# Graph layer: adjacency build, attention mixing, graph convolutions, eight-expert feed-forward

A Trainium2 kernel in raw Bass, and a series of changes to it. Each change is traced through the code, then its result is given.

The kernel sorts edges into records, scatters them to DRAM from GpSimd and loads them back as `recL`; attention mixing runs before the adjacency build, and graph products and an eight-expert feed-forward follow it. For each of 25 tiles DVE builds one-hot blocks in `bc` (two halves of `HT`) and `br` (slots 2 and 3 of `ADJ`), weighting some blocks itself, and ACT scales the other `bc` blocks in place by `recL`. PE multiplies 25 block pairs into PSUM banks 0 to 6, ACT copies each bank into `ADJ` slot 0 or 1, and SP stores the slot to `adj_dram`. `s_hot` announces built one-hots, `s_wgt` scaled blocks, `s_bmm` matmuls, `s_bev` copied banks and `s_ast` stores. `PARTS` splits a tile into blocks 0 to 7, 8 to 15 and 16 to 24, so that the engines can work on different parts.

## The inputs

The reference program's inputs, by name, type and shape:

~~~text
x: float32 [3125, 256]
src: int32 [53125]
dst: int32 [53125]
edge_weight: float32 [53125]
L0_gnn_W0: float32 [128, 256]
L0_gnn_b0: float32 [128]
L0_gnn_W1: float32 [128, 128]
L0_gnn_b1: float32 [128]
L0_mix_wq: float32 [256, 256]
L0_mix_wk: float32 [256, 256]
L0_mix_wv: float32 [256, 256]
L0_mix_wo: float32 [256, 256]
L0_mix_bo: float32 [256]
L0_mix_ln_k_g: float32 [64]
L0_mix_ln_k_b: float32 [64]
L0_mix_ln_v_g: float32 [64]
L0_mix_ln_v_b: float32 [64]
L0_ffn_gate_w: float32 [256, 8]
L0_ffn_gate_b: float32 [8]
L0_ffn_w1: float32 [8, 256, 1024]
L0_ffn_b1: float32 [8, 1024]
L0_ffn_w2: float32 [8, 1024, 256]
L0_ffn_b2: float32 [8, 256]
~~~

## The kernel

This version passes the check below. Parts that the changes do not touch are left out, as marked.

~~~python
from contextlib import ExitStack, contextmanager
import concourse.bass as bass
from concourse import mybir
from concourse.alu_op_type import AluOpType as ALU
F32 = mybir.dt.float32
BF16 = mybir.dt.bfloat16
F16 = mybir.dt.float16
I32 = mybir.dt.int32
ACT = mybir.ActivationFunctionType
AX_X = mybir.AxisListType.X
ds = bass.ds
N = 3125
E = 53125
D = 256
H = 128
P = 128
NT = 25
NE = 8
CAPX = 489
XS = 512
F = 1024
NH = 8
HD = 64
FMAX = 3.4028234663852886e38
LAST = N - (NT - 1) * P
NP = NT * P
NR = 25
NG = NT * NR
CAP = P
EP = 125
ET = E // EP
B5 = 5
NB = ET // B5
OHW = NG
MAGIC = float(1.5 * 2 ** 23)
CHUNK = 391
EPS = 1e-5
NWL = 18
NTR = 24
PARTS = ((0, 8, 0, 2), (8, 16, 2, 4), (16, NR, 4, 7))
DW = 2
SLOTS = 5
def ge(eng, semaphore, value):
    if not isinstance(value, int) or value > 0:
        eng.wait_ge(semaphore, value)
def tiles(eng, step):
    for j in range(SLOTS):
        step(j, j)
    with eng.Fori(1, NT // SLOTS) as i:
        for s in range(SLOTS):
            step(i * SLOTS + s, s)
def tiles_ahead(eng, ahead, step):
    ahead(0, 0)
    for j in range(SLOTS):
        ahead(j + 1, (j + 1) % SLOTS)
        step(j, j)
    with eng.Fori(1, NT // SLOTS - 1) as i:
        for s in range(SLOTS):
            ahead(i * SLOTS + s + 1, (s + 1) % SLOTS)
            step(i * SLOTS + s, s)
    for s in range(SLOTS):
        j = NT - SLOTS + s
        if j + 1 < NT:
            ahead(j + 1, (s + 1) % SLOTS)
        step(j, s)
def straight_ahead(ahead, step):
    ahead(0, 0)
    for j in range(NT):
        if j + 1 < NT:
            ahead(j + 1, (j + 1) % SLOTS)
        step(j, j % SLOTS)
def graph_program(nc, a, out):
    ctx = ExitStack()
    with ctx:
        def sb(name, shape, dt=F32):
            return ctx.enter_context(nc.sbuf_tensor(name, shape, dt))
        def sem(name):
            return ctx.enter_context(nc.semaphore(name))
        def dram(name, shape, dt=F32):
            return nc.dram_tensor(name, shape, dt, kind="Internal").ap()
# ... lines 81 to 85 left out
        XN = sb("XN", [P, NT, D])
        HT = sb("HT", [P, 2, NP])
        ADJ = sb("ADJ", [P, SLOTS, NP])
        P01 = sb("P01", [P, NT, D])
        Y = sb("Y", [P, NT, H])
# ... lines 91 to 147 left out
        gate_b = rows[:, D + H:D + H + NE]
        vg_r = rows[:, 2 * D + NE:2 * D + NE + HD]
        vb_r = rows[:, 2 * D + NE + HD:2 * D + NE + 2 * HD]
        cols = sb("cols", [P, 4])
        gvb = sb("gvb", [P, 2, HD])
        hm = sb("hm", [P, 2, NH])
        KC = adjf[:, 0:NT * 512].rearrange("p (t n) -> p t n", t=NT)
        sq = adjf[:, NT * 512:NT * 512 + SLOTS * 512].rearrange("p (s n) -> p s n", s=SLOTS)
        hvar = sb("hvar", [P, NT * NH])
        hrs = sb("hrs", [P, NT * NH])
        hta = adjf[:, NT * 512 + SLOTS * 512:NT * 512 + SLOTS * 512 + NT * NH]
        khat = sq
        kvp = sb("kvp", [P, 2, P])
        kvc = sb("kvc", [P, 2, 4])
        M = sb("M", [P, 2, D])
        bc = [HT[:, k, :].rearrange("p (g n) -> p g n", g=NR) for k in range(2)]
        br = [ADJ[:, 2 + k, :].rearrange("p (g n) -> p g n", g=NR) for k in range(2)]
        nmx = sb("nmx", [P, SLOTS])
        rsum = sb("rsum", [P, SLOTS])
        rrec = sb("rrec", [P, SLOTS])
        LG = yf[:, 0:NT * NE].rearrange("p (t e) -> p t e", e=NE)
        OH8 = yf[:, NT * NE:2 * NT * NE].rearrange("p (t e) -> p t e", e=NE)
        ta8 = kvp[:, :, :].rearrange("p a b -> p (a b)")[:, 0:NT * NE].rearrange("p (t e) -> p t e", e=NE)
        tb8 = M[:, 0, 0:NT * NE].rearrange("p (t e) -> p t e", e=NE)
        tc8 = M[:, 1, 0:NT * NE].rearrange("p (t e) -> p t e", e=NE)
        rt = yf[:, 2 * NT * NE:3 * NT * NE].rearrange("p (a t) -> p a t", t=NT)
        sidx = sb("sidx", [P, NT], I32)
        gidx = sb("gidx", [P, NT], I32)
        kp = sb("kp", [P, NT])
        w1s = adjf[:, 0:4096].rearrange("p (s c f) -> p s c f", s=2, c=2)
        w2s = adjf[:, 4096:8192].rearrange("p (s c f) -> p s c f", s=2, c=8)
        xbs = adjf[:, 8192:10240].rearrange("p (s c f) -> p s c f", s=2, c=4)
# ... lines 180 to 183 left out
        G = P01
# ... lines 185 to 196 left out
        ps = ctx.enter_context(nc.psum_tensor("ps", [P, 8, 512], F32))
        s_edge = sem("s_edge")
        s_x = sem("s_x")
        s_zero = sem("s_zero")
        s_recz = sem("s_recz")
        s_const = sem("s_const")
        s_constv = sem("s_constv")
        s_dve = sem("s_dve")
        s_oh = sem("s_oh")
        s_rank = sem("s_rank")
        s_rankrd = sem("s_rankrd")
        s_idx = sem("s_idx")
        s_rec = sem("s_rec")
        s_prep = sem("s_prep")
        s_scat = [sem(f"s_scat{i}") for i in range(2)]
        s_recl = sem("s_recl")
        s_hot = sem("s_hot")
        s_wgt = sem("s_wgt")
        s_tail = sem("s_tail")
        s_bmm = sem("s_bmm")
        s_bev = sem("s_bev")
        s_ast = [sem(f"s_ast{i}") for i in range(2)]
        s_ald = [sem(f"s_ald{i}") for i in range(SLOTS)]
        s_stage = sem("s_stage")
        s_xn = sem("s_xn")
        s_stats = sem("s_stats")
        s_var = sem("s_var")
        s_root = sem("s_root")
        s_carry = sem("s_carry")
        s_tile = sem("s_tile")
        s_acc = sem("s_acc")
        s_w = sem("s_w")
        s_wt = sem("s_wt")
        s_wtv = sem("s_wtv")
# ... lines 231 to 296 left out
        def more_rounds(eng):
            count = eng.value_load(rounds[0:1, 0:1], min_val=1, max_val=E // CAP + 1)
            with eng.If(count > 1):
                with eng.Fori(1, count) as k:
                    yield k
        block = ctx.enter_context(nc.Block())
        @block.sync
        def _(sp):
# ... lines 305 to 319 left out
            sp.wait_ge(s_zero, 3)
            sp.dma_start(rec_dram.rearrange("(s g) f -> s (g f)", g=NG), zeros).then_inc(s_recz, 16)
            sp.dma_start(X1[:, 0:NT - 1, :], a["x"][0:(NT - 1) * P, :].rearrange("(j p) d -> p j d", p=P)).then_inc(s_x, 16)
            sp.wait_ge(s_const, 6)
# ... lines 324 to 327 left out
            sp.wait_ge(s_scat[1], 16 * B5 * (NB // 2))
            sp.dma_start(recL.rearrange("p g f -> p (g f)"), rec_dram.rearrange("(s g) f -> s (g f)", g=NG)).then_inc(s_recl, 16)
            def store(j, slot):
                sp.wait_ge(s_bev, 7 * (j + 1))
                sp.dma_start(adj_dram[ds(j, 1), :, :].rearrange("a p n -> p (a n)"), ADJ[:, slot, :]).then_inc(s_ast[slot], 16)
            with sp.Fori(0, NT // 2) as i:
                store(i * 2, 0)
                store(i * 2 + 1, 1)
            store(NT - 1, 0)
            sp.wait_ge(s_ast[0], 16 * (NT // 2 + 1))
            sp.wait_ge(s_ast[1], 16 * (NT // 2))
            sp.wait_ge(s_rounds, 1)
            with more_rounds(sp) as k:
                sp.wait_ge(m_zero, k)
                sp.dma_start(rec_dram.rearrange("(s g) f -> s (g f)", g=NG), zeros).then_inc(m_clear, 16)
                sp.wait_ge(m_scat, 16 * ET)
                sp.dma_start(recL.rearrange("p g f -> p (g f)"), rec_dram.rearrange("(s g) f -> s (g f)", g=NG)).then_inc(m_recl, 16)
                with sp.Fori(0, NT) as j:
                    tile = k * NT + j - NT
                    sp.dma_start(ADJ[:, 0, :], adj_dram[ds(j, 1), :, :].rearrange("a p n -> p (a n)")).then_inc(m_load, 16)
                    sp.wait_ge(m_add, tile * NR + NR)
                    sp.dma_start(adj_dram[ds(j, 1), :, :].rearrange("a p n -> p (a n)"), ADJ[:, 0, :]).then_inc(m_store, 16)
                    sp.wait_ge(m_store, tile * 16 + 16)
                    sp.sem_inc(m_carry, 1)
            for half in range(2):
                def load(j, slot, first):
                    if not (first and half == 0):
                        sp.wait_ge(s_tile, half * NT + j - SLOTS + 1)
                    sp.dma_start(ADJ[:, slot, 0:4 * CHUNK],
                                 adj_dram[ds(j, 1), :, half * 4 * CHUNK:(half + 1) * 4 * CHUNK].rearrange("a p n -> p (a n)")).then_inc(s_ald[slot], 16)
                for j in range(SLOTS):
                    load(j, j, True)
# ... lines 360 to 362 left out
            for l in (0, 1):
                def load(j, slot):
                    if l == 0:
                        if isinstance(j, int):
# ... lines 367 to 369 left out
                    else:
                        if isinstance(j, int):
                            sp.wait_ge(s_zt[0], NT - SLOTS + 1 + j)
                        else:
                            sp.wait_ge(s_zt[1], j - SLOTS + 1)
                    sp.dma_start(ADJ[:, slot, 0:8 * CHUNK], adj_dram[ds(j, 1), :, 0:8 * CHUNK].rearrange("a p n -> p (a n)")).then_inc(s_ald[slot], 16)
                tiles(sp, load)
            sp.wait_ge(s_zt[1], NT)
            sp.dma_start(b2_b, a["L0_ffn_b2"].rearrange("e d -> (e d)").partition_broadcast(P)).then_inc(s_b2, 16)
            def weights(e, s):
                sp.dma_start(w1s[:, s, :, :], a["L0_ffn_w1"][ds(e, 1), :, :].rearrange("a (c p) f -> p (a c) f", p=P)).then_inc(s_wl[s], 16)
                sp.dma_start(w2s[:, s, :, :], a["L0_ffn_w2"][ds(e, 1), :, :].rearrange("a (c p) f -> p (a c) f", p=P)).then_inc(s_wl[s], 16)
            def tokens(e, s):
                sp.dma_start(xbs[:, s, :, :], xbuf_dram[ds(e * XS, XS), :].rearrange("(c p) f -> p c f", p=P)).then_inc(s_wl[s], 16)
            def ystore(e, s):
                sp.wait_ge(s_yv, 4 * (e + 1))
                sp.dma_start(ybuf_dram[ds(e * XS, XS), :].rearrange("(c p) f -> p c f", p=P), ybs[:, s, :, :]).then_inc(s_yst[s], 16)
# ... lines 387 to 411 left out
        def _(gp):
# ... lines 413 to 427 left out
            def scatter(b, q):
# ... lines 429 to 433 left out
                for i in range(B5):
                    gp.indirect_dma_start(rec_dram[:, :], bass.IndirectOffsetOnAxis(ap=idx5[:, q, i:i + 1], axis=0),
                                          rec5[:, q, i, :], None, bounds_check=CAP * NG - 1, oob_is_err=False).then_inc(s_scat[q], 16)
            scatter(0, 0)
            with gp.Fori(0, NB // 2) as m:
                scatter(m * 2 + 1, 1)
                scatter(m * 2 + 2, 0)
            gp.wait_ge(s_ast[0], 16 * (NT // 2 + 1))
            gp.wait_ge(s_ast[1], 16 * (NT // 2))
            gp.wait_ge(s_rounds, 1)
            with more_rounds(gp) as k:
# ... lines 445 to 449 left out
                with gp.Fori(0, NB) as b:
# ... lines 451 to 455 left out
                    for i in range(B5):
                        gp.indirect_dma_start(rec_dram[:, :], bass.IndirectOffsetOnAxis(ap=idx5[:, 0, i:i + 1], axis=0),
                                              rec5[:, 0, i, :], None, bounds_check=CAP * NG - 1, oob_is_err=False).then_inc(m_scat, 16)
                    gp.wait_ge(m_scat, b * (16 * B5) + 16 * B5)
                    gp.wait_ge(m_own, batch + 1)
# ... lines 461 to 465 left out
            for j in range(NT):
                n = P if j < NT - 1 else LAST
                gp.indirect_dma_start(xbuf_dram[:, :], bass.IndirectOffsetOnAxis(ap=sidx[0:n, j:j + 1], axis=0),
                                      XN[0:n, j, :], None, bounds_check=NE * XS - 1, oob_is_err=False).then_inc(s_disp, 16)
            for s in range(2):
                gp.wait_ge(s_yst[s], 16 * NE // 2)
# ... lines 472 to 476 left out
        def _(act):
            act.wait_ge(s_prep, 1)
            def batch(b, q, first):
                if not first:
                    act.wait_ge(s_scat[q], 16 * B5 * ((b - q) // 2) if isinstance(b, int) else first_wait(b, q))
                nc.scalar.copy(rec5[:, q, :, :], rec[:, ds(b * B5, B5), :]).then_inc(s_rec, 1)
            batch(0, 0, True)
            batch(1, 1, True)
            batch(2, 0, False)
            with act.Fori(1, NB // 2) as m:
                for k, q in ((1, 1), (2, 0)):
                    act.wait_ge(s_scat[q], (m + (1 if q == 0 else 0)) * (16 * B5))
                    nc.scalar.copy(rec5[:, q, :, :], rec[:, ds((m * 2 + k) * B5, B5), :]).then_inc(s_rec, 1)
            act.wait_ge(s_var, 1)
            nc.scalar.activation(lnr[:, :], lnb[:, :], ACT.Sqrt).then_inc(s_root, 1)
            def kv(j, s):
                act.wait_ge(phase["mixa", "prod"], j + 1)
                bank = ps[:, 5 + s % 3, :]
                nc.scalar.copy(KC[:, ds(j, 1), :].rearrange("p a d -> p (a d)"), bank)
                ge(act, s_hred, j - SLOTS + 1)
                nc.scalar.activation(sq[:, s, :], bank, ACT.Square).then_inc(s_sq, 1)
            act.wait_ge(s_recz, 16)
            act.wait_ge(s_xz, 64)
            tiles(act, kv)
            act.wait_ge(s_hvar, 1)
            nc.scalar.activation(hrs[:, :], hvar[:, :], ACT.Sqrt).then_inc(s_hroot, 1)
            def weigh(j, k, c):
                g0, g1 = PARTS[c][0:2]
                act.wait_ge(s_hot, (j * len(PARTS) + c) * 2 + 1)
                act.sem_inc(m_carry, 1)
                for g in range(g0 + DW, g1):
                    nc.scalar.activation(bc[k][:, g, :], bc[k][:, g, :], ACT.Copy, scale=recL[:, ds(j * NR + g, 1), 2]).then_inc(s_wgt, 1)
            def evac(j, slot, c, first):
                if c == 0 and not first:
                    act.wait_ge(s_ast[slot], (j - slot) * 8)
                for q in range(*PARTS[c][2:4]):
                    w = min(4, NR - 4 * q)
                    act.wait_ge(s_bmm, j * NR + 4 * q + w)
                    dst = ADJ[:, slot, :].rearrange("p (r g) -> p r g", g=NR)[:, :, 4 * q:4 * q + w]
                    nc.scalar.copy(dst, ps[:, q, 0:w * P].rearrange("p (g r) -> p r g", r=P)).then_inc(s_bev, 1)
            def both(j, slot, first):
                for c in range(len(PARTS)):
                    if not (isinstance(j, int) and j == NT - 1):
                        weigh(j + 1, 1 - slot, c)
                    evac(j, slot, c, first)
            for c in range(len(PARTS)):
                weigh(0, 0, c)
            both(0, 0, True)
            both(1, 1, True)
            with act.Fori(1, NT // 2) as i:
                both(i * 2, 0, False)
                both(i * 2 + 1, 1, False)
            both(NT - 1, 0, False)
            act.wait_ge(s_xn, NT)
            for half in range(2):
                def st(j, slot, first):
                    if not (first and half == 0):
                        act.wait_ge(s_tile, half * NT + j - SLOTS + 1)
                    nc.scalar.copy(stage[:, slot, :], XN[:, ds(j, 1), :].rearrange("p a d -> p (a d)")).then_inc(s_stage, 1)
                for j in range(SLOTS):
                    st(j, j, True)
                with act.Fori(1, NT // SLOTS) as i:
                    for j in range(SLOTS):
                        st(i * SLOTS + j, j, False)
                act.wait_ge(s_tile, (half + 1) * NT)
                for dd in range(2):
                    for q in range(4):
                        c = (half * 4 + q) * CHUNK
                        nc.scalar.copy(HT[:, dd, c:c + CHUNK], ps[:, dd * 4 + q, 0:CHUNK]).then_inc(s_acc, 1)
            def tanh(l):
                def step(j, s):
                    act.wait_ge(s_sum[l], j + 1)
                    t = P01[:, ds(j, 1), l * H:(l + 1) * H].rearrange("p a d -> p (a d)")
                    nc.scalar.activation(t, t, ACT.Tanh).then_inc(s_tanh[l], 1)
                return step
            def tanh0(j, s):
                act.wait_ge(s_sum[0], j + 1)
                nc.scalar.activation(work[:, s, 0:H], work[:, s, 0:H], ACT.Tanh).then_inc(s_tanh[0], 1)
            for l in (0, 1):
                def st(j, s):
                    if l == 0:
                        if isinstance(j, int):
                            act.wait_ge(phase["hn", "turned"], NT)
                            act.wait_ge(phase["hn", "read"], NT)
                        else:
                            act.wait_ge(s_zt[0], j - SLOTS + 1)
                        nc.scalar.copy(stage[:, s, 0:H], Y[:, ds(j, 1), :].rearrange("p a d -> p (a d)")).then_inc(s_stage, 1)
                    else:
                        if isinstance(j, int):
                            act.wait_ge(phase["sm0", "turned"], NT)
                            act.wait_ge(s_sm[0], NT)
                        else:
                            act.wait_ge(s_zt[1], j - SLOTS + 1)
                        nc.scalar.copy(stage[:, s, 0:H], P01[:, ds(j, 1), 0:H].rearrange("p a d -> p (a d)")).then_inc(s_stage, 1)
# ... lines 571 to 578 left out
                for q in range(8):
                    c = q * CHUNK
                    if l == 0:
                        nc.scalar.activation(HT[:, 0, c:c + CHUNK], ps[:, q, 0:CHUNK], ACT.Identity, bias=cols[:, 0:1]).then_inc(s_z[l], 1)
                    else:
                        nc.scalar.copy(HT[:, 0, c:c + CHUNK], ps[:, q, 0:CHUNK]).then_inc(s_z[l], 1)
                def ex(j, s):
                    act.wait_ge(s_nm[l], j + 1)
                    ge(act, s_sm[0] if l == 0 else s_sum[1], j - SLOTS + 1)
                    nc.scalar.activation(work[:, s, 0:H], ps[:, s % 3, 0:H], ACT.Exp, bias=nmx[:, s:s + 1],
                                         accum_out=rsum[:, s:s + 1]).then_inc(s_ex[l], 1)
# ... lines 590 to 597 left out
            def rows_out(e, s):
                for c in range(2):
                    act.wait_ge(s_xbt, 2 * e + c + 1)
                    nc.scalar.copy(xbT[:, s, c, :], ps[:, c, :]).then_inc(s_xbv, 1)
            def hidden(e):
                for f in range(8):
                    act.wait_ge(s_hid, 8 * e + f + 1)
                    if f == 0:
                        ge(act, s_y, 4 * e)
                    nc.scalar.activation(hmT[:, f, 0:CAPX], ps[:, 2 + f % 3, 0:CAPX], ACT.Relu, bias=b1T[:, f, ds(e, 1)]).then_inc(s_hidv, 1)
# ... lines 608 to 617 left out
        def _(dve):
            v = nc.vector
            chain = [0]
            def link(ins):
                chain[0] += 1
                ins.then_inc(s_dve, 1)
                dve.wait_ge(s_dve, chain[0])
# ... lines 625 to 661 left out
            dve.wait_ge(s_zero, 3)
            def onehot(t, slot):
                v.tensor_scalar(oh[:, slot, 0:NG], iota_g[0:EP, 0:NG], key[:, ds(t, 1)], None, ALU.is_equal).then_inc(s_oh, 1)
            def rank(t, i, par, q):
                dve.wait_ge(s_rank, t + 1)
                v.tensor_tensor_reduce(out=junk[:, i % 5, 0:NG], in0=ps[0:EP, 2 * par:2 * par + 2, :].rearrange("p b n -> p (b n)")[:, 0:NG],
                                       in1=oh[:, i % 5, 0:NG], scale=1.0, scalar=0.0, op0=ALU.mult, op1=ALU.add,
                                       accum_out=pos5[:, q, i % 5:i % 5 + 1]).then_inc(s_rankrd, 1)
                onehot(t + 2, (i + 2) % 5)
            def slots(b, q, wait):
                if wait is not None:
                    dve.wait_ge(s_scat[q], wait)
                dve.wait_ge(s_rankrd, (b + 1) * B5)
                v.scalar_tensor_tensor(out=idx5[:, q, :], in0=pos5[:, q, :], scalar=float(NG),
                                       in1=key[:, ds(b * B5, B5)], op0=ALU.mult, op1=ALU.add).then_inc(s_idx, 1)
                v.tensor_copy(pos_all[:, ds(b * B5, B5)], pos5[:, q, :])
# ... lines 678 to 712 left out
            def col(n):
                return ps[:, n // 4, (n % 4) * P:(n % 4 + 1) * P]
# ... lines 715 to 730 left out
            def turn(tag):
                def step(j, s):
                    dve.wait_ge(phase[tag, "turned"], j + 1)
                    ge(dve, phase[tag, "prod"], j - SLOTS + 1)
                    v.tensor_copy(work[:, s, :], ps[:, s, 0:D]).then_inc(phase[tag, "xt"], 1)
                return step
            def hsum(j, s):
                dve.wait_ge(s_sq, j + 1)
                v.tensor_reduce(hvar[:, ds(j * NH, NH)], sq[:, s, :].rearrange("p (h d) -> p h d", d=HD), AX_X, ALU.add).then_inc(s_hred, 1)
# ... lines 740 to 749 left out
            def normed(j, s):
                ge(dve, s_kvt, j - SLOTS + 1)
                v.tensor_tensor(khat[:, s, :].rearrange("p (h d) -> p h d", d=HD),
                                KC[:, ds(j, 1), :].rearrange("p a (h d) -> p (a h) d", d=HD),
                                hrs[:, ds(j * NH, NH)].unsqueeze(2).to_broadcast([P, NH, HD]), ALU.mult).then_inc(s_khat, 1)
            tiles(dve, normed)
            dve.wait_ge(s_kvt, NT)
# ... lines 757 to 773 left out
                link(v.tensor_scalar(k2, k2, 1.0 / N, None, ALU.mult))
                link(v.memset(kvp[0:HD, c, HD:P], 0.0))
                link(v.memset(kvp[HD:P, c, 0:HD], 0.0))
            v.engine_nop().then_inc(s_kvp, 1)
            dve.wait_ge(s_t1, 1)
            v.tensor_copy(work[:, 0, :], ps[:, 0, 0:D])
            v.tensor_copy(work[:, 1, :], ps[:, 1, 0:D]).then_inc(s_t1v, 1)
            dve.wait_ge(s_m, 1)
            v.tensor_copy(M[:, 0, :], ps[:, 2, 0:D])
            v.tensor_copy(M[:, 1, :], ps[:, 3, 0:D]).then_inc(s_mv, 1)
            def mixed(j, s):
                dve.wait_ge(phase["mixb", "prod"], j + 1)
                xj = X1[:, ds(j, 1), :].rearrange("p a d -> p (a d)")
                v.tensor_tensor(xj, xj, ps[:, 5 + s % 3, 0:D], ALU.add).then_inc(phase["mixb", "read"], 1)
            tiles_ahead(dve, turn("mixb"), mixed)
            dve.wait_ge(s_recl, 16)
            def pairs(j, k, first):
                for g0, g1, _, _ in PARTS:
                    if not first:
                        dve.wait_ge(s_bmm, (j - 2) * NR + g1)
                    gw = g0 + DW
                    for g in range(g0, gw):
                        n = ds(j * NR + g, 1)
                        v.tensor_scalar(bc[k][:, g, :], iota_n[:, :], recL[:, n, 0], recL[:, n, 2], ALU.is_equal, ALU.mult)
                    for to, field, a0 in ((bc, 0, gw), (br, 1, g0)):
                        v.tensor_tensor(to[k][:, a0:g1, :], iota_n[:, :].unsqueeze(1).to_broadcast([P, g1 - a0, P]),
                                        recL[:, ds(j * NR + a0, g1 - a0), field].unsqueeze(2).to_broadcast([P, g1 - a0, P]),
                                        ALU.is_equal).then_inc(s_hot, 1)
            pairs(0, 0, True)
            pairs(1, 1, True)
            with dve.Fori(1, NT // 2) as i:
                pairs(i * 2, 0, False)
                pairs(i * 2 + 1, 1, False)
            pairs(NT - 1, 0, False)
            dve.wait_ge(s_bmm, NG)
            v.memset(HT[:, :, 8 * CHUNK:NP], 0.0).then_inc(s_tail, 1)
            dve.wait_ge(s_rounds, 1)
            with more_rounds(dve) as k:
                v.tensor_scalar(pos_all, pos_all, -float(CAP), None, ALU.add).then_inc(m_dve, 1)
                dve.wait_ge(m_dve, k * 3 - 2)
                v.tensor_scalar(big_all, pos_all, 0.0, 1.0e8, ALU.is_lt, ALU.mult).then_inc(m_dve, 1)
                v.scalar_tensor_tensor(out=low_all, in0=pos_all, scalar=float(NG), in1=key[:, 0:ET], op0=ALU.mult, op1=ALU.add).then_inc(m_dve, 1)
                dve.wait_ge(m_dve, k * 3)
                v.tensor_tensor(idx_all, low_all, big_all, ALU.add).then_inc(m_idx, 1)
                dve.wait_ge(m_recl, k * 16)
                dve.sem_inc(m_carry, 1)
                with dve.Fori(0, NT) as j:
                    tile = k * NT + j - NT
                    dve.wait_ge(m_load, tile * 16 + 16)
                    dve.sem_inc(m_carry, 1)
                    with dve.Fori(0, NR) as r:
                        block_n = tile * NR + r
                        g = ds(j * NR + r, 1)
                        v.tensor_scalar(ohc[:, 0, :], iota_n[:, :], recL[:, g, 0], recL[:, g, 2], ALU.is_equal, ALU.mult)
                        v.tensor_scalar(ohr[:, 0, :], iota_n[:, :], recL[:, g, 1], None, ALU.is_equal).then_inc(m_pair, 1)
                        dve.wait_ge(m_mm, block_n + 1)
                        part = ADJ[:, 0, :].rearrange("p (r g) -> p r g", g=NR)[:, :, ds(r, 1)].rearrange("p r a -> p (r a)")
                        v.tensor_tensor(part, part, ps[:, 7, 0:P], ALU.add).then_inc(m_add, 1)
                        dve.wait_ge(m_add, block_n + 1)
            def hrow(j, s):
                dve.wait_ge(phase["hn", "turned"], j + 1)
                v.tensor_copy(XN[:, j, :], ps[:, s, 0:D])
                v.tensor_copy(Y[:, j, :], ps[:, s, D:D + H]).then_inc(phase["hn", "read"], 1)
            for j in range(NT):
                hrow(j, j % 7)
            for l in (0, 1):
                def mx(j, s):
                    dve.wait_ge(phase[f"sm{l}", "turned"], j + 1)
                    ge(dve, s_ex[l], j - SLOTS + 1)
                    v.tensor_reduce(nmx[:, s:s + 1], ps[:, s % 3, 0:H], AX_X, ALU.max, negate=True).then_inc(s_nm[l], 1)
                def scaled(j, s):
                    dve.wait_ge(s_ex[l], j + 1)
# ... lines 846 to 856 left out
                    def summed(j, s):
                        if isinstance(j, int) and j < SLOTS:
                            dve.wait_ge(s_sm[0], NT)
                        else:
                            dve.wait_ge(s_x1h, j - SLOTS + 1)
                        v.tensor_tensor(work[:, s, 0:H], P01[:, ds(j, 1), 0:H].rearrange("p a d -> p (a d)"),
                                        XN[:, ds(j, 1), 0:H].rearrange("p a d -> p (a d)"), ALU.add).then_inc(s_sum[0], 1)
                    def added0(j, s):
                        dve.wait_ge(s_tanh[0], j + 1)
                        xj = X1[:, ds(j, 1), 0:H].rearrange("p a d -> p (a d)")
                        v.tensor_tensor(xj, xj, work[:, s, 0:H], ALU.add).then_inc(s_x1h, 1)
                    tiles_ahead(dve, summed, added0)
            def added(j, s):
                dve.wait_ge(s_tanh[1], j + 1)
                xj = X1[:, ds(j, 1), H:2 * H].rearrange("p a d -> p (a d)")
                v.tensor_tensor(xj, xj, P01[:, ds(j, 1), H:2 * H].rearrange("p a d -> p (a d)"), ALU.add).then_inc(s_x1, 1)
            def stats(j, s):
                dve.wait_ge(s_x1, j + 1)
                v.bn_stats(bst[:, ds(j, 1), :].rearrange("p a d -> p (a d)"), X1[:, ds(j, 1), :].rearrange("p a d -> p (a d)")).then_inc(s_stats, 1)
# ... lines 876 to 882 left out
            def logit(j, s):
                dve.wait_ge(phase["gate", "prod"], j + 1)
                v.tensor_copy(LG[:, ds(j, 1), :].rearrange("p a d -> p (a d)"), ps[:, 5 + s % 3, 0:NE]).then_inc(phase["gate", "read"], 1)
# ... lines 886 to 888 left out
            def wide(t):
                return t.unsqueeze(2).to_broadcast([P, NT, NE])
# ... lines 891 to 921 left out
            def yblock(e, s):
                for c in range(4):
                    n = min(P, CAPX - c * P)
                    dve.wait_ge(s_y, 4 * e + c + 1)
                    if c == 0:
                        ge(dve, s_yst[s], 16 * ((e - s) // 2) if isinstance(e, int) else yblock.turns)
                    v.tensor_tensor(ybs[0:n, s, c, :], ps[0:n, 5 + c % 2, 0:D], b2_b[0:n, ds(e * D, D)], ALU.add).then_inc(s_yv, 1)
# ... lines 929 to 962 left out
        def _(pe):
            pe.wait_ge(s_constv, 1)
            def ranks(t, i, par, first):
                acc = ps[0:EP, 2 * par:2 * par + 2, :].rearrange("p b n -> p (b n)")
                start = first and t < 2
                if not start:
                    pe.wait_ge(s_rankrd, t - 1)
                pe.wait_ge(s_oh, t + 1)
                for n, (lhs, s) in enumerate(((notbefore, (i - 2) % 5), (ones_b, (i - 1) % 5), (before, i % 5))):
                    for c0, c1 in ((0, 512), (512, NG)):
                        last = nc.tensor.matmul(acc[:, c0:c1], lhs[0:EP, 0:EP], oh[:, s, c0:c1],
                                                start=bool(start and n == 0), stop=True, skip_group_check=True)
                last.then_inc(s_rank, 1)
            for t in range(3 * B5):
                ranks(t, t % 5, t % 2, True)
            with pe.Fori(1, NB // 2) as m:
                for i in range(10):
                    ranks(m * 10 + 5 + i, i % 5, (1 + i) % 2, False)
            def blocks(j, par, first):
                starts = [part[0] for part in PARTS]
                weighed = 0
                for g in range(NR):
                    q, k = g // 4, g % 4
                    if g in starts:
                        c = starts.index(g)
                        pe.wait_ge(s_hot, (j * len(PARTS) + c) * 2 + 2)
                    if k == 0 and not first:
                        pe.wait_ge(s_bev, (j - 1) * 7 + q + 1)
                    if g >= starts[c] + DW:
                        weighed += 1
                        pe.wait_ge(s_wgt, j * (NR - DW * len(PARTS)) + weighed)
                    nc.tensor.matmul(ps[:, q, k * P:(k + 1) * P], bc[par][:, g, :], br[par][:, g, :], start=True, stop=True).then_inc(s_bmm, 1)
            pe.wait_ge(s_rankrd, ET)
            pe.wait_ge(s_max, 1)
            nc.tensor.transpose(ps[0:1, 7, 0:EP], pmax[:, :], ident[0:EP, 0:EP]).then_inc(s_max, 1)
            pe.wait_ge(s_w, 16 * NWL)
            def flip(dst, src, n=P):
                return nc.tensor.transpose(dst, src, ident[0:n, 0:n])
            for w, name in enumerate((wk_n, wv_n)):
                for r in range(2):
                    for c in range(2):
                        flip(ps[:, c, w * D + r * P:w * D + (r + 1) * P], name[:, r, c * P:(c + 1) * P]).then_inc(s_wt, 1)
            for r in range(2):
                for c in range(2):
                    flip(ps[:, 2, c * D + r * P:c * D + (r + 1) * P], wo_n[:, r, c * P:(c + 1) * P]).then_inc(s_wt, 1)
            for c in range(2):
                flip(ps[:, 3, c * P:(c + 1) * P], W0_n[:, c * P:(c + 1) * P]).then_inc(s_wt, 1)
            flip(ps[:, 3, 2 * P:3 * P], W1_n).then_inc(s_wt, 1)
            for f in range(8):
                flip(ps[:, 4, f * NE:(f + 1) * NE], b1_n[:, f * P:(f + 1) * P], NE).then_inc(s_wt, 1)
            nc.tensor.matmul(ps[:, 4, 64:64 + 2 * HD], ones_f[0:1, :], rows[:, 2 * D + NE:2 * D + NE + 2 * HD], start=True, stop=True).then_inc(s_wt, 1)
            def turns(tag, ready):
                def step(j, s):
                    pe.wait_ge(ready, j + 1)
                    ge(pe, phase[tag, "xt"], j - SLOTS + 1)
                    flip(ps[:, s, 0:P], XN[:, j, 0:P])
                    flip(ps[:, s, P:2 * P], XN[:, j, P:2 * P]).then_inc(phase[tag, "turned"], 1)
                return step
            def product(tag, weight, width, bias, read):
                def step(j, s):
                    pe.wait_ge(phase[tag, "xt"], j + 1)
                    ge(pe, read, j - 1)
                    o = ps[:, 5 + s % 3, 0:width]
                    nc.tensor.matmul(o, work[:, s, 0:P], weight[:, 0, :], start=True, stop=False)
                    last = nc.tensor.matmul(o, work[:, s, P:2 * P], weight[:, 1, :], start=False, stop=bias is None)
                    if bias is not None:
                        last = nc.tensor.matmul(o, ones_f[0:1, :], bias, start=False, stop=True)
                    last.then_inc(phase[tag, "prod"], 1)
                return step
            pe.wait_ge(s_wtv, 1)
            straight_ahead(turns("mixa", s_xn), product("mixa", wkvT, 2 * D, None, s_sq))
            def kvprod(j, s):
                pe.wait_ge(s_khat, j + 1)
                first = isinstance(j, int) and j == 0
                for c in range(2):
                    kh = khat[:, s, c * P:(c + 1) * P]
                    nc.tensor.matmul(ps[:, 4 + c, 0:P], kh, khat[:, s, D + c * P:D + (c + 1) * P], start=first, stop=True, skip_group_check=True)
                    nc.tensor.matmul(ps[:, 2 + c, 0:1], kh, ones_f[:, 0:1], start=first, stop=True, skip_group_check=True)
                nc.tensor.matmul(ps[:, 6, 0:D], ones_f[:, :], khat[:, s, D:2 * D], start=first, stop=True, skip_group_check=True).then_inc(s_kvt, 1)
            tiles(pe, kvprod)
            pe.wait_ge(s_kvp, 1)
            for c in range(2):
                last = nc.tensor.matmul(ps[:, c, 0:D], kvp[:, c, :], wq_n[:, c, :], start=True, stop=True)
            last.then_inc(s_t1, 1)
            pe.wait_ge(s_t1v, 1)
            for i in range(2):
                for c in range(2):
                    last = nc.tensor.matmul(ps[:, 2 + i, 0:D], work[:, c, i * P:(i + 1) * P], woT[:, c, :], start=(c == 0), stop=(c == 1))
            last.then_inc(s_m, 1)
            pe.wait_ge(s_mv, 1)
            straight_ahead(turns("mixb", s_xn), product("mixb", M, D, bo_r, phase["mixb", "read"]))
            pe.wait_ge(phase["mixb", "read"], NT)
            blocks(0, 0, True)
            blocks(1, 1, False)
            with pe.Fori(1, NT // 2) as i:
                blocks(i * 2, 0, False)
                blocks(i * 2 + 1, 1, False)
            blocks(NT - 1, 0, False)
            pe.wait_ge(s_bev, 7 * NT)
            with more_rounds(pe) as k:
                with pe.Fori(0, NG) as g:
                    block_n = k * NG + g - NG
                    pe.wait_ge(m_pair, block_n + 1)
                    nc.tensor.matmul(ps[:, 7, 0:P], ohc[:, 0, :], ohr[:, 0, :], start=True, stop=True).then_inc(m_mm, 1)
                    pe.wait_ge(m_add, block_n + 1)
            def spmm1(half):
                def tile(j, slot, loaded, first):
                    pe.wait_ge(s_ald[slot], loaded)
                    pe.wait_ge(s_stage, half * NT + j + 1)
                    for dd in range(2):
                        for q in range(4):
                            last = nc.tensor.matmul(ps[:, dd * 4 + q, 0:CHUNK], stage[:, slot, dd * H:(dd + 1) * H],
                                                    ADJ[:, slot, q * CHUNK:(q + 1) * CHUNK], start=first, stop=True, skip_group_check=True)
                    last.then_inc(s_tile, 1)
                if half == 0:
                    pe.wait_ge(s_bev, 7 * NT)
                else:
                    pe.wait_ge(s_acc, 8)
                r = NT // SLOTS
                for j in range(SLOTS):
                    tile(j, j, (half * r + 1) * 16, j == 0)
                with pe.Fori(1, r) as i:
                    for j in range(SLOTS):
                        tile(i * SLOTS + j, j, (i + half * r + 1) * 16, False)
            spmm1(0)
            spmm1(1)
            pe.wait_ge(s_acc, 16)
            pe.wait_ge(s_tail, 1)
            for j in range(NT):
                b = j % 7
                ge(pe, phase["hn", "read"], j - 6)
                t = [HT[:, c, j * P:(j + 1) * P] for c in range(2)]
                flip(ps[:, b, 0:P], t[0])
                flip(ps[:, b, P:2 * P], t[1])
                nc.tensor.matmul(ps[:, b, D:D + H], t[0], W0T[:, 0, :], start=True, stop=False, skip_group_check=True)
                nc.tensor.matmul(ps[:, b, D:D + H], t[1], W0T[:, 1, :], start=False, stop=True, skip_group_check=True).then_inc(phase["hn", "turned"], 1)
            pe.wait_ge(phase["hn", "read"], NT)
            for l in (0, 1):
                def ztile(j, s):
                    k = (2 + l) * (NT // SLOTS)
                    pe.wait_ge(s_ald[s], (k + 1) * 16 if isinstance(j, int) else (ztile.i + k + 1) * 16)
                    pe.wait_ge(s_stage, (2 + l) * NT + j + 1)
                    first = isinstance(j, int) and j == 0
                    for q in range(8):
                        last = nc.tensor.matmul(ps[:, q, 0:CHUNK], stage[:, s, 0:H], ADJ[:, s, q * CHUNK:(q + 1) * CHUNK],
                                                start=first, stop=True, skip_group_check=True)
                    last.then_inc(s_zt[l], 1)
# ... lines 1110 to 1115 left out
                for j in range(NT):
                    pe.wait_ge(s_z[l], min(max(3, (j * P + P - 1) // CHUNK + 1), 8))
                    ge(pe, s_ex[l], j - 1)
                    o = ps[:, j % SLOTS % 3, 0:H]
# ... lines 1120 to 1122 left out
                    else:
                        nc.tensor.matmul(o, t, W1T[:, :], start=True, stop=False)
                        nc.tensor.matmul(o, ones_f[0:1, :], gb1_r, start=False, stop=True).then_inc(phase["sm1", "turned"], 1)
                pe.wait_ge(s_ex[l], NT)
            straight_ahead(turns("gate", s_xn2), product("gate", gate_w, NE, gate_b, phase["gate", "read"]))
            pe.wait_ge(s_one8, 1)
            oh8 = OH8[:, :, :].rearrange("p t e -> p (t e)")
            nc.tensor.matmul(ps[:, 0, 0:NT * NE], upto[:, :], oh8, start=True, stop=True)
            nc.tensor.matmul(ps[:, 1, 0:NT * NE], ones_f[:, :], oh8, start=True, stop=True).then_inc(s_cnt, 1)
            pe.wait_ge(s_slot, 1)
            def rows_in(e, s, loaded):
                pe.wait_ge(s_wl[s], loaded)
                ge(pe, s_xbv, 2 * e)
                for c in range(2):
                    for b in range(4):
                        last = flip(ps[:, c, b * P:(b + 1) * P], xbs[:, s, b, c * P:(c + 1) * P])
                    last.then_inc(s_xbt, 1)
            def up(e, s):
                pe.wait_ge(s_xbv, 2 * e + 2)
                for f in range(8):
                    ge(pe, s_hidv, 8 * e + f - 2)
                    for c in range(2):
                        last = nc.tensor.matmul(ps[:, 2 + f % 3, 0:CAPX], w1s[:, s, c, f * P:(f + 1) * P], xbT[:, s, c, 0:CAPX],
                                                start=(c == 0), stop=(c == 1))
                    last.then_inc(s_hid, 1)
# ... lines 1148 to 1169 left out
            pe.wait_ge(s_check, 1)
            nc.tensor.matmul(ps[0:1, 0, 0:1], check[:, :], ones_f[:, 0:1], start=True, stop=True).then_inc(s_check, 1)
_INS = ["x", "src", "dst", "edge_weight", "L0_gnn_W0", "L0_gnn_b0", "L0_gnn_W1", "L0_gnn_b1", "L0_mix_wq", "L0_mix_wk", "L0_mix_wv",
        "L0_mix_wo", "L0_mix_bo", "L0_mix_ln_k_g", "L0_mix_ln_k_b", "L0_mix_ln_v_g", "L0_mix_ln_v_b", "L0_ffn_gate_w", "L0_ffn_gate_b",
        "L0_ffn_w1", "L0_ffn_b1", "L0_ffn_w2", "L0_ffn_b2"]
def kernel(**inputs):
# ... lines 1176 to 1180 left out
    for name in _INS:
        v = np.ascontiguousarray(inputs[name])
        arrays[f"in_{name}"] = v
        aps[name] = nc.dram_tensor(f"in_{name}", v.shape, mybir.dt.from_np(v.dtype), kind="ExternalInput").ap()
    out = nc.dram_tensor("out_0", (N, D), F32, kind="ExternalOutput").ap()
# ... lines 1186 to 1189 left out
~~~

## The check

Each version is built for the chip and then run in the instruction-level simulator with its race detector on. The run must end, and the outputs must be finite and agree with the reference within bounds. A version can fail by a data race (a PSUM bank conflict among them), a semaphore race, a deadlock, NaN or inf, wrong values, a read of memory that it has not written, or a refusal by the build. The simulator fills memory that was never written with NaN and refuses most reads of bytes that still belong to an earlier tile.

## Change 1, to the kernel above

~~~diff
--- before.py
+++ after.py
@@ -38,7 +38,7 @@
 NWL = 18
 NTR = 24
 PARTS = ((0, 8, 0, 2), (8, 16, 2, 4), (16, NR, 4, 7))
-DW = 2
+DW = 3
 SLOTS = 5
 def ge(eng, semaphore, value):
     if not isinstance(value, int) or value > 0:
@@ -500,33 +500,30 @@
             tiles(act, kv)
             act.wait_ge(s_hvar, 1)
             nc.scalar.activation(hrs[:, :], hvar[:, :], ACT.Sqrt).then_inc(s_hroot, 1)
-            def weigh(j, k, c):
-                g0, g1 = PARTS[c][0:2]
-                act.wait_ge(s_hot, (j * len(PARTS) + c) * 2 + 1)
-                act.sem_inc(m_carry, 1)
-                for g in range(g0 + DW, g1):
-                    nc.scalar.activation(bc[k][:, g, :], bc[k][:, g, :], ACT.Copy, scale=recL[:, ds(j * NR + g, 1), 2]).then_inc(s_wgt, 1)
-            def evac(j, slot, c, first):
-                if c == 0 and not first:
-                    act.wait_ge(s_ast[slot], (j - slot) * 8)
-                for q in range(*PARTS[c][2:4]):
-                    w = min(4, NR - 4 * q)
-                    act.wait_ge(s_bmm, j * NR + 4 * q + w)
+            def evac(j, slot, first):
+                for q in range(7):
+                    w = 4 if q < 6 else 1
+                    if q == 0 and not first:
+                        act.wait_ge(s_ast[slot], j * 8 if slot == 0 else (j - 1) * 8)
+                    act.wait_ge(s_bmm, j * NR + min(4 * q + 4, NR))
                     dst = ADJ[:, slot, :].rearrange("p (r g) -> p r g", g=NR)[:, :, 4 * q:4 * q + w]
                     nc.scalar.copy(dst, ps[:, q, 0:w * P].rearrange("p (g r) -> p r g", r=P)).then_inc(s_bev, 1)
-            def both(j, slot, first):
-                for c in range(len(PARTS)):
-                    if not (isinstance(j, int) and j == NT - 1):
-                        weigh(j + 1, 1 - slot, c)
-                    evac(j, slot, c, first)
-            for c in range(len(PARTS)):
-                weigh(0, 0, c)
-            both(0, 0, True)
-            both(1, 1, True)
+            def weigh(j, k):
+                act.wait_ge(s_hot, 2 * j + 1)
+                act.sem_inc(m_carry, 1)
+                for g in range(DW, NR):
+                    nc.scalar.activation(bc[k][:, g, :], bc[k][:, g, :], ACT.Copy, scale=recL[:, ds(j * NR + g, 1), 2]).then_inc(s_wgt, 1)
+            weigh(0, 0)
+            weigh(1, 1)
+            evac(0, 0, True)
+            weigh(2, 0)
+            evac(1, 1, True)
             with act.Fori(1, NT // 2) as i:
-                both(i * 2, 0, False)
-                both(i * 2 + 1, 1, False)
-            both(NT - 1, 0, False)
+                weigh(i * 2 + 1, 1)
+                evac(i * 2, 0, False)
+                weigh(i * 2 + 2, 0)
+                evac(i * 2 + 1, 1, False)
+            evac(NT - 1, 0, False)
             act.wait_ge(s_xn, NT)
             for half in range(2):
                 def st(j, slot, first):
@@ -788,17 +785,15 @@
             tiles_ahead(dve, turn("mixb"), mixed)
             dve.wait_ge(s_recl, 16)
             def pairs(j, k, first):
-                for g0, g1, _, _ in PARTS:
-                    if not first:
-                        dve.wait_ge(s_bmm, (j - 2) * NR + g1)
-                    gw = g0 + DW
-                    for g in range(g0, gw):
-                        n = ds(j * NR + g, 1)
-                        v.tensor_scalar(bc[k][:, g, :], iota_n[:, :], recL[:, n, 0], recL[:, n, 2], ALU.is_equal, ALU.mult)
-                    for to, field, a0 in ((bc, 0, gw), (br, 1, g0)):
-                        v.tensor_tensor(to[k][:, a0:g1, :], iota_n[:, :].unsqueeze(1).to_broadcast([P, g1 - a0, P]),
-                                        recL[:, ds(j * NR + a0, g1 - a0), field].unsqueeze(2).to_broadcast([P, g1 - a0, P]),
-                                        ALU.is_equal).then_inc(s_hot, 1)
+                if not first:
+                    dve.wait_ge(s_bmm, (j - 1) * NR)
+                for g in range(DW):
+                    n = ds(j * NR + g, 1)
+                    v.tensor_scalar(bc[k][:, g, :], iota_n[:, :], recL[:, n, 0], recL[:, n, 2], ALU.is_equal, ALU.mult)
+                v.tensor_tensor(bc[k][:, DW:NR, :], iota_n[:, :].unsqueeze(1).to_broadcast([P, NR - DW, P]),
+                                recL[:, ds(j * NR + DW, NR - DW), 0].unsqueeze(2).to_broadcast([P, NR - DW, P]), ALU.is_equal).then_inc(s_hot, 1)
+                v.tensor_tensor(br[k], iota_n[:, :].unsqueeze(1).to_broadcast([P, NR, P]),
+                                recL[:, ds(j * NR, NR), 1].unsqueeze(2).to_broadcast([P, NR, P]), ALU.is_equal).then_inc(s_hot, 1)
             pairs(0, 0, True)
             pairs(1, 1, True)
             with dve.Fori(1, NT // 2) as i:
@@ -979,18 +974,13 @@
                 for i in range(10):
                     ranks(m * 10 + 5 + i, i % 5, (1 + i) % 2, False)
             def blocks(j, par, first):
-                starts = [part[0] for part in PARTS]
-                weighed = 0
+                pe.wait_ge(s_hot, 2 * j + 2)
                 for g in range(NR):
                     q, k = g // 4, g % 4
-                    if g in starts:
-                        c = starts.index(g)
-                        pe.wait_ge(s_hot, (j * len(PARTS) + c) * 2 + 2)
                     if k == 0 and not first:
                         pe.wait_ge(s_bev, (j - 1) * 7 + q + 1)
-                    if g >= starts[c] + DW:
-                        weighed += 1
-                        pe.wait_ge(s_wgt, j * (NR - DW * len(PARTS)) + weighed)
+                    if g >= DW:
+                        pe.wait_ge(s_wgt, j * (NR - DW) + g - DW + 1)
                     nc.tensor.matmul(ps[:, q, k * P:(k + 1) * P], bc[par][:, g, :], br[par][:, g, :], start=True, stop=True).then_inc(s_bmm, 1)
             pe.wait_ge(s_rankrd, ET)
             pe.wait_ge(s_max, 1)
~~~

The change sets DW to 3 and replaces the per-part building, weighing and evacuation of each tile's one-hots with whole-tile steps, ACT weighing all of the next tile before it copies out the current one. Two things are to be checked: whether the new order of weigh and evac lets every wait on s_hot, s_bmm and s_bev be met, and whether the s_wgt threshold in blocks matches the block weigh has just scaled.

`pairs` now raises `s_hot` twice per tile: 2j+1 once `bc` is built, 2j+2 once `br` is. `weigh` waits for the first value and `blocks` for the second. ACT runs weigh 0, weigh 1, evac 0, weigh 2, evac 1 and so on, so weigh j+1 stands between evac j-1 and evac j. Weigh j+1 needs `pairs` of tile j+1, which waits for `s_bmm` at j*25, the blocks of tiles 0 to j-1. Those need weighs up to j-1 and evacs up to j-2, all earlier on ACT. Evac j needs blocks j, which need weigh j and the seven `s_bev` increments of evac j-1, also earlier, and, through `s_ast`, the store of tile j-2, which needs evac j-2. Every wait points backwards, so no circle forms.

`weigh` scales g = 3 to 24, 22 increments per tile, and block g brings `s_wgt` to 22j + g - 2. `blocks` waits for `j * (NR - DW) + g - DW + 1`, the same number. Blocks 0 to 2 carry their weight from `tensor_scalar`. A half of `bc` is rebuilt only after tile j-2's last matmul, which had waited for that tile's 22nd scaling.

Verdict: it passes the check.

Result: the version passed the check.

## Change 2, on top of change 1

~~~diff
--- before.py
+++ after.py
@@ -785,15 +785,17 @@
             tiles_ahead(dve, turn("mixb"), mixed)
             dve.wait_ge(s_recl, 16)
             def pairs(j, k, first):
-                if not first:
-                    dve.wait_ge(s_bmm, (j - 1) * NR)
-                for g in range(DW):
-                    n = ds(j * NR + g, 1)
-                    v.tensor_scalar(bc[k][:, g, :], iota_n[:, :], recL[:, n, 0], recL[:, n, 2], ALU.is_equal, ALU.mult)
-                v.tensor_tensor(bc[k][:, DW:NR, :], iota_n[:, :].unsqueeze(1).to_broadcast([P, NR - DW, P]),
-                                recL[:, ds(j * NR + DW, NR - DW), 0].unsqueeze(2).to_broadcast([P, NR - DW, P]), ALU.is_equal).then_inc(s_hot, 1)
-                v.tensor_tensor(br[k], iota_n[:, :].unsqueeze(1).to_broadcast([P, NR, P]),
-                                recL[:, ds(j * NR, NR), 1].unsqueeze(2).to_broadcast([P, NR, P]), ALU.is_equal).then_inc(s_hot, 1)
+                for g0, g1, _, _ in PARTS:
+                    if not first:
+                        dve.wait_ge(s_bmm, (j - 2) * NR + g1)
+                    gw = g0 + DW
+                    for g in range(g0, gw):
+                        n = ds(j * NR + g, 1)
+                        v.tensor_scalar(bc[k][:, g, :], iota_n[:, :], recL[:, n, 0], recL[:, n, 2], ALU.is_equal, ALU.mult)
+                    for to, field, a0 in ((bc, 0, gw), (br, 1, g0)):
+                        v.tensor_tensor(to[k][:, a0:g1, :], iota_n[:, :].unsqueeze(1).to_broadcast([P, g1 - a0, P]),
+                                        recL[:, ds(j * NR + a0, g1 - a0), field].unsqueeze(2).to_broadcast([P, g1 - a0, P]),
+                                        ALU.is_equal).then_inc(s_hot, 1)
             pairs(0, 0, True)
             pairs(1, 1, True)
             with dve.Fori(1, NT // 2) as i:
~~~

The change makes pairs build each tile's one-hots part by part over PARTS again, leaving weigh, evac and blocks in whole-tile form. Two things are to be checked: whether the s_hot thresholds in weigh and blocks match the increments pairs makes per tile, and whether each block of bc is multiplied by its recL weight exactly once between pairs and weigh.

`PARTS` has three entries and each raises `s_hot` twice, so `pairs` makes six increments per tile. `weigh` still waits for `2 * j + 1` and `blocks` for `2 * j + 2`, which count two per tile. For tile 0 `weigh(0, 0)` passes at 1. That increment rides on the `tensor_tensor` that writes `bc[0][:, 3:8, :]` only.

`weigh` then runs g = 3 to 24 with no further wait on DVE. Its sixth activation reads `bc[0][:, 8, :]`, in `HT`. DVE writes that block with the second part's `tensor_scalar`, which it issues after the `br` build that gives the second increment. No wait orders this write before the ACT read, so the read races with it.

The weights are wrong as well. The `tensor_scalar` calls already weight blocks 8 to 10 and 16 to 18, and `weigh` scales all of 3 to 24, so these six blocks would get their weight twice even if the waits were mended. That fault shows only in compared outputs, whereas the unordered access to `HT` is met in the first tile, before PE's matmul for g = 8, which waits for this same activation.

Verdict: it fails with a data race.

Result: the version failed with a data race.

~~~text
RaceCondition: Single-core race (core 0)
READ(HT) without proper synchronization with prior op WRITE(HT) which is DVE instruction #1718, but this READ is only synchronized with DVE instructions through #1716.
Prior Instruction I-3410 : DVE TensorScalarPtr out=[dt.float32@HT_set+1024:[[6400, 128], [1, 128]]] in=[dt.float32@iota_n_set:[[128, 128], [1, 128]], dt.float32@Y_set+32:[[3200, 128], [4, 1]], dt.float32@Y_set+34:[[3200, 128], [4, 1]]] op0=AluOpType.is_equal reverse0=False op1=AluOpType.mult reverse1=False apply_transpose=False is_tensor_scalar_addr=False is_scalar_tensor_tensor=False is_tensor_tensor_scan=False negate_second_output=False 
[cut]
~~~

## Change 3, to the kernel above

~~~diff
--- before.py
+++ after.py
@@ -38,7 +38,7 @@
 NWL = 18
 NTR = 24
 PARTS = ((0, 8, 0, 2), (8, 16, 2, 4), (16, NR, 4, 7))
-DW = 2
+DW = 3
 SLOTS = 5
 def ge(eng, semaphore, value):
     if not isinstance(value, int) or value > 0:
@@ -788,17 +788,15 @@
             tiles_ahead(dve, turn("mixb"), mixed)
             dve.wait_ge(s_recl, 16)
             def pairs(j, k, first):
-                for g0, g1, _, _ in PARTS:
-                    if not first:
-                        dve.wait_ge(s_bmm, (j - 2) * NR + g1)
-                    gw = g0 + DW
-                    for g in range(g0, gw):
-                        n = ds(j * NR + g, 1)
-                        v.tensor_scalar(bc[k][:, g, :], iota_n[:, :], recL[:, n, 0], recL[:, n, 2], ALU.is_equal, ALU.mult)
-                    for to, field, a0 in ((bc, 0, gw), (br, 1, g0)):
-                        v.tensor_tensor(to[k][:, a0:g1, :], iota_n[:, :].unsqueeze(1).to_broadcast([P, g1 - a0, P]),
-                                        recL[:, ds(j * NR + a0, g1 - a0), field].unsqueeze(2).to_broadcast([P, g1 - a0, P]),
-                                        ALU.is_equal).then_inc(s_hot, 1)
+                if not first:
+                    dve.wait_ge(s_bmm, (j - 1) * NR)
+                for g in range(DW):
+                    n = ds(j * NR + g, 1)
+                    v.tensor_scalar(bc[k][:, g, :], iota_n[:, :], recL[:, n, 0], recL[:, n, 2], ALU.is_equal, ALU.mult)
+                v.tensor_tensor(bc[k][:, DW:NR, :], iota_n[:, :].unsqueeze(1).to_broadcast([P, NR - DW, P]),
+                                recL[:, ds(j * NR + DW, NR - DW), 0].unsqueeze(2).to_broadcast([P, NR - DW, P]), ALU.is_equal).then_inc(s_hot, 1)
+                v.tensor_tensor(br[k], iota_n[:, :].unsqueeze(1).to_broadcast([P, NR, P]),
+                                recL[:, ds(j * NR, NR), 1].unsqueeze(2).to_broadcast([P, NR, P]), ALU.is_equal).then_inc(s_hot, 1)
             pairs(0, 0, True)
             pairs(1, 1, True)
             with dve.Fori(1, NT // 2) as i:
@@ -979,18 +977,13 @@
                 for i in range(10):
                     ranks(m * 10 + 5 + i, i % 5, (1 + i) % 2, False)
             def blocks(j, par, first):
-                starts = [part[0] for part in PARTS]
-                weighed = 0
+                pe.wait_ge(s_hot, 2 * j + 2)
                 for g in range(NR):
                     q, k = g // 4, g % 4
-                    if g in starts:
-                        c = starts.index(g)
-                        pe.wait_ge(s_hot, (j * len(PARTS) + c) * 2 + 2)
                     if k == 0 and not first:
                         pe.wait_ge(s_bev, (j - 1) * 7 + q + 1)
-                    if g >= starts[c] + DW:
-                        weighed += 1
-                        pe.wait_ge(s_wgt, j * (NR - DW * len(PARTS)) + weighed)
+                    if g >= DW:
+                        pe.wait_ge(s_wgt, j * (NR - DW) + g - DW + 1)
                     nc.tensor.matmul(ps[:, q, k * P:(k + 1) * P], bc[par][:, g, :], br[par][:, g, :], start=True, stop=True).then_inc(s_bmm, 1)
             pe.wait_ge(s_rankrd, ET)
             pe.wait_ge(s_max, 1)
~~~

The change sets DW to 3 and makes pairs and blocks work on whole tiles, while weigh and evac on ACT keep the per-part form. Two things are to be checked: whether the s_hot thresholds in weigh can be reached with the increments pairs now makes, and whether weigh scales the blocks, and raises s_wgt by the counts, that blocks waits for.

`pairs` now raises `s_hot` twice per tile, while `weigh` waits for `(j * len(PARTS) + c) * 2 + 1`, six per tile. ACT begins with `weigh(0, 0, c)` for c = 0, 1, 2, which wait for 1, 3 and 5. DVE builds tiles 0 and 1 without a wait and brings `s_hot` to 4. The fifth increment belongs to `pairs` of tile 2, which first waits for `s_bmm` at `(j - 1) * NR` = 25.

With DW = 3 the first two weighs scale blocks 3 to 7 and 11 to 15, so `s_wgt` is 10. In `blocks(0, 0, True)` PE needs `s_wgt` at g - 2 for g >= 3. It issues g = 0 to 12, thirteen matmuls, and stops at g = 13, which needs 11. DVE waits for PE's 25 matmuls, PE for ACT's eleventh scaling, ACT for DVE's fifth increment: the circle is closed before any evac.

The counts differ too: `weigh` would scale 16 blocks per tile against the 22 that `blocks` expects, and blocks 8 to 10 and 16 to 18 would stay unweighted. Wrong values need outputs to compare, and the run stops in tile 0.

Verdict: it deadlocks.

Result: the version deadlocked.

~~~text
DeadlockException: Deadlock detected!
simulate(): machine quiescent with 40 timeline(s) still parked — deadlock:
  Core 0: DVE waits for PE, PE waits for ACT, ACT waits for DVE.
  The program has branches, so an instruction said to be still to come may never run.
  Core 0: DVE is stuck at I-7849 (FusedRegOps, just before kernel.py:795): s_bmm (Sem119) is 13 and must be >= 25. PE I-5849 (Matmult, kernel.py:987) would add 1,
~~~
